# A change to a kernel

A Trainium2 kernel in raw Bass. Each change is traced through the code before it is run; then its result is given, and at the end why.

## The inputs

From the reference program:

~~~python
kernel_name = 'mk_gps_d1_gnn_r8_761aa2'
~~~

The reference program's inputs, by name, type and shape:

~~~text
x: float32 [1250, 512]
src: int32 [20000]
dst: int32 [20000]
L0_gnn_W_self: float32 [512, 512]
L0_gnn_W_neigh: float32 [512, 512]
L0_gnn_b: float32 [512]
L0_mix_Wq: float32 [512, 512]
L0_mix_bq: float32 [512]
L0_mix_Wk: float32 [512, 512]
L0_mix_bk: float32 [512]
L0_mix_Wv: float32 [512, 512]
L0_mix_bv: float32 [512]
L0_mix_Wo: float32 [512, 512]
L0_mix_bo: float32 [512]
L0_mix_bn_scale: float32 [512]
L0_mix_bn_bias: float32 [512]
L0_mix_bn_mean: float32 [512]
L0_mix_bn_var: float32 [512]
L0_ffn_Wq: float32 [512, 512]
L0_ffn_bq: float32 [512]
L0_ffn_Wk: float32 [512, 512]
L0_ffn_bk: float32 [512]
L0_ffn_Wv: float32 [512, 512]
L0_ffn_bv: float32 [512]
L0_ffn_Wo: float32 [512, 512]
L0_ffn_bo: float32 [512]
L0_ffn_g1: float32 [512]
L0_ffn_beta1: float32 [512]
L0_ffn_g2: float32 [512]
L0_ffn_beta2: float32 [512]
L0_ffn_Wg: float32 [512, 8]
L0_ffn_bg: float32 [8]
L0_ffn_W1: float32 [8, 512, 256]
L0_ffn_b1: float32 [8, 256]
L0_ffn_W2: float32 [8, 256, 512]
L0_ffn_b2: float32 [8, 512]
~~~

## The kernel

This version passes the check below. Parts that the changes do not touch are left out, as marked.

~~~python
import concourse.bass as bass
from concourse import mybir
from contextlib import ExitStack
F32 = mybir.dt.float32
F32R = mybir.dt.float32r
BF16 = mybir.dt.bfloat16
F16 = mybir.dt.float16
I32 = mybir.dt.int32
U32 = mybir.dt.uint32
ALU = mybir.AluOpType
ACT = mybir.ActivationFunctionType
AX = mybir.AxisListType
N, D, E = 1250, 512, 20000
P = 128
T = -(-N // P)
NP = T * P
KC = D // P
PIECES = [(0, 512), (512, 1024), (1024, NP)]
COUNT_PIECES = [(0, 512), (512, 1024), (1024, NP + 2)]
CE = 125
CH = E // CE
CP = CH // 2
NH, DH = 8, 64
ZR = 32
NE, HID = 8, 256
UNITS = NH * T
LN_EPS = 1e-5
BIG = 10000.0
def rows(t):
    return min(P, N - t * P)
def cols(t):
    return slice(t * P, t * P + rows(t))
def gps_layer(nc, x, src, dst, w_all, mix_bq, mix_bv, mix_rows, ffn_bq, ffn_bk, ffn_rows,
              wg, bg, b1, b2, out):
    ctx = ExitStack()
    with ctx:
        arena = ctx.enter_context(nc.sbuf_tensor("arena", [P, 212480 // 4], F32))
        base = (nc.sbuf_base - 212480)
        at = [base + (-base) % 32]
        def place(name, shape, dt, offset):
            return nc.alloc_sbuf_tensor_at(name, shape, dt, offset=offset)
        def region(size):
            o = at[0]
            at[0] += -(-size // 32) * 32
            return o
        r_act, r_b, r_w, r_stage = region(40960), region(40960), region(32768), region(8192)
        r_acc, r_rows, r_p, r_over = region(20480), region(12288), region(10240), region(40960)
        def small(name, shape, dt):
            n = 1
            for s in shape[1:]:
                n *= s
            return place(name, shape, dt, region(n * mybir.dt.size(dt)))
        act_h = place("act_h", [P, KC, NP], F32R, r_act)
        act_l = place("act_l", [P, KC, NP], F32R, r_act + 20480)
        context_f = place("context_f", [P, KC, NP], F32, r_act + 20480)
# ... lines 56 to 78 left out
        bv_rep_l = place("bv_rep_l", [P, KC, P], F32R, o); o += 2048
        edge_i = place("edge_i", [CP, 4, CE], I32, o)
        edge_f = place("edge_f", [CP, 4, CE], F32, o + 2016); o += 4032
        work1 = place("work1", [P, D], F32, o); o += 2048
        assert o <= r_over + 40960
        val_h = place("val_h", [P, T, NH, DH + ZR], F32R, r_p)
        val_l = place("val_l", [P, T, NH, DH], F32R, r_p + 30720)
        val_f = place("val_f", [P, T, NH, DH], F32, r_p + 30720)
        stack_x = place("stack_x", [P, 4, NP], F32R, r_acc)
        pr = place("pr", [P, 2, NP], F32, r_w)
        pr_l = place("pr_l", [P, 2, NP], F32R, r_w)
        pr_h = place("pr_h", [P, 2, NP], F32R, r_w + 10240)
        piece_max = place("piece_max", [P, T, 3], F32, r_w + 20480)
        neg_max = place("neg_max", [P, P], F32, r_w + 20608)
        max_parts = place("max_parts", [P, P], F32, r_w + 21120)
        tile_mask = place("tile_mask", [P, T], F32, r_w + 21632)
        tok = place("tok", [P, T, D], F32, r_over)
        hid_h = place("hid_h", [P, 2, 640], F32R, r_over + 30720)
        hid_l = place("hid_l", [P, 2, 640], F32R, r_over + 35840)
        ident = small("ident", [P, P], F32)
        ones = small("ones", [P, P], F32)
        zero16 = small("zero16", [P, D], BF16)
        edge_t = small("edge_t", [CE, 2, CH + 1], F32)
        lohi = small("lohi", [CP, 4], F32)
        mv = small("mv", [P, T, 2], F32)
# ... lines 104 to 141 left out
        qk_dram = nc.dram_tensor("qk_dram", [2, NH, 2, DH, NP], F32, kind="Internal").ap()
        x1_dram = nc.dram_tensor("x1_dram", [N, D], F32, kind="Internal").ap()
        slot = {s: ctx.enter_context(nc.psum_tensor(s, [P, 512 * n], F32))[:, :]
                for s, n in (("W0", 3), ("W1", 3), ("N0", 1), ("N1", 1))}
        def sem(name):
            return ctx.enter_context(nc.semaphore(name))
        filled = {s: sem("filled_" + s) for s in slot}
        drained = {s: sem("drained_" + s) for s in slot}
        jobs, used = {}, {s: 0 for s in slot}
        def book(key, s):
            jobs[key] = (s, used[s])
            used[s] += 1
# ... lines 154 to 183 left out
        pieces_no = [0]
        def book_narrow(key):
            book(key, "N%d" % (pieces_no[0] % 2))
            pieces_no[0] += 1
        def max_tiles(i):
            h, t = divmod(i, T)
            return [(h + 1, a) for a in ([0, 1] if t == 0 else [t + 1] if t < T - 1 else []) if h + 1 < NH]
        def book_maxima(h, t):
            for c in range(len(PIECES)):
                book_narrow(("max", h, t, c))
            if t == T - 1:
                book_narrow(("turn", h))
        for t in range(T):
            book_maxima(0, t)
        for i in range(UNITS):
            book(("ST", i), "W0")
            for h, t in max_tiles(i):
                book_maxima(h, t)
        for h in range(NH):
            book(("AV", h), "W1")
        for t in range(T):
            book(("sa", t), "N%d" % (t % 2))
        for k in range(KC):
            book(("tkT", k), "W%d" % (k % 2))
        book("logits", "W0")
        book("lgrows", "N0")
        book("ohT", "W1")
        for e in range(NE):
            book(("mask", e), "W%d" % (e % 2))
        def wait_filled(eng, key):
            s, n = jobs[key]
            eng.wait_ge(filled[s], n + 1)
            return slot[s]
        def wait_drained(eng, key):
            s, n = jobs[key]
            eng.wait_ge(drained[s], n + 1)
        s_x = [sem("x_in%d" % t) for t in range(T)]
        s_edge, s_const = sem("edges_in"), sem("column_constants_in")
# ... lines 222 to 229 left out
        s_hi = sem("hi_written")
        s_hot = [sem("onehots_ready%d" % i) for i in range(2)]
        s_hotfree = [sem("onehots_used%d" % i) for i in range(2)]
        s_deg = sem("degrees_read")
        s_max, s_exp, s_pfree = sem("mix_max"), sem("mix_exp"), sem("mix_prob_used")
        s_bqp, s_bvr = sem("bq_pair_ready"), sem("bv_rep_ready")
        s_vh, s_vl, s_vpad = sem("v_hi"), sem("v_lo"), sem("v_blocks")
        s_store = [sem("qk_store%d" % i) for i in range(4)]
        s_stack = [sem("stack_in%d" % i) for i in range(3)]
        s_amax = sem("maxima_found")
        s_clear, s_shift, s_ppad = sem("stack_cleared"), sem("maxima_in_stack"), sem("prob_pads")
        s_phi, s_plo, s_av = sem("prob_hi"), sem("prob_lo"), sem("prob_used")
        s_ctx, s_chi, s_clo = sem("context_ready"), sem("context_hi"), sem("context_lo")
        s_spill, s_x1 = sem("x1_stored"), sem("x1_back")
        s_pads, s_mixdone = sem("pads_zeroed"), sem("mix_rows_done")
        s_tok, s_route = sem("tokens_ready"), sem("router_step")
        s_wg, s_b2 = sem("router_weights_in"), sem("b2_in")
        s_gelu, s_hm, s_hh, s_hl = sem("gelu"), sem("hidden_masked"), sem("hidden_hi"), sem("hidden_lo")
        s_hfill = [sem("h_filled%d" % i) for i in range(3)]
        s_y, s_yd, s_hused = sem("y_filled"), sem("y_drained"), sem("hidden_used")
        s_fin, s_out = sem("row_final"), sem("out_stored")
        W_NEIGH, W_SELF, W_QT, W_KT, W_VT, W_MO, W_V, W_Q, W_K, W_O = range(10)
        LAST_USE = {W_NEIGH: ("y", T - 1), W_SELF: ("self", T - 1), W_QT: ("foldM", KC - 1), W_KT: "bt",
                    W_VT: ("foldN", KC - 1), W_MO: "bvo", W_V: ("v", T - 1),
                    W_O: ("sa", T - 1)}
        QK = [(0, 0), (0, 1), (1, 0), (1, 1), (0, 2), (0, 3), (1, 2), (1, 3)]
        LAST_USE[W_Q], LAST_USE[W_K] = ("qk", 5), ("qk", 7)
        Q1, Q2, K1, K2 = range(4)
        def stack(h):
            b = (h + 2) % 3
            return stack_x if b == 2 else big[:, 4 * b:4 * b + 4, :]
        UP, DOWN = 10, 11
        GROUPS = NE // 2 * 2
        n_units = UP + NE
        STEPS = GROUPS * KC
        R_LN = 2 * KC * (GROUPS - 1) + 2
        HT = NP // 2
        PW = HT // 2
        block = ctx.enter_context(nc.Block())
        @block.sync
        def _(sp):
            sp.dma_start(edge_i[:, 0:2, :], src.rearrange("(j p e) -> p j e", j=2, p=CP)).then_inc(s_edge, 16)
            sp.dma_start(edge_i[:, 2:4, :], dst.rearrange("(j p e) -> p j e", j=2, p=CP)).then_inc(s_edge, 16)
            for t in range(T):
                sp.dma_start(acc[0:rows(t), t, :], x[cols(t), :]).then_inc(s_x[t], 16)
            for i, a in enumerate((mix_bq, mix_bv, ffn_bq, ffn_bk)):
                sp.dma_start(cols_c[:, i * KC:(i + 1) * KC], a).then_inc(s_const, 16)
            sp.dma_start(c_b1, b1).then_inc(s_const, 16)
            sp.dma_start(c_bg, bg).then_inc(s_const, 16)
            def unit(u):
                if u:
                    sp.wait_ge(s_split, 2 * u)
                sp.dma_start(stage[:, :, :], w_all[u]).then_inc(s_stage, 16)
            unit(0)
            for i in range(6):
                sp.dma_start(row_c[:, i, :], mix_rows[i:i + 1, :].to_broadcast([P, D])).then_inc(s_rowc, 16)
            for u in range(1, W_Q):
                unit(u)
            sp.wait_ge(s_mixdone, T)
            for i in range(6):
                sp.dma_start(row_c[:, i, :], ffn_rows[i:i + 1, :].to_broadcast([P, D])).then_inc(s_ffnrow, 16)
            for u in (W_Q, W_K):
                unit(u)
            for t in range(T):
                sp.dma_start(x1_dram[cols(t), :], acc[0:rows(t), t, :]).then_inc(s_spill, 16)
            def load_stack(h):
                b, st = (h + 2) % 3, stack(h)
                sp.dma_start(st[:, Q1, :].bitcast(F32), qk_dram[0, h].rearrange("a d n -> (a d) n")).then_inc(s_stack[b], 16)
                for dst_, which, part in ((st[0:DH, Q2, :], 0, 0), (st[0:DH, K1, :], 1, 0),
                                          (st[DH:P, K1, :], 1, 0), (st[0:DH, K2, :], 1, 1)):
                    sp.dma_start(dst_.bitcast(F32), qk_dram[which, h, part]).then_inc(s_stack[b], 16)
# ... lines 301 to 309 left out
                    sp.wait_ge(s_store[2], 64)
                    sp.wait_ge(s_spill, 16 * T)
                    sp.wait_ge(s_rows, 2 * T)
                    load_stack(0)
            for i in range(4):
                sp.wait_ge(s_store[i], 2 * 64)
            unit(W_O)
            for h in range(1, NH):
                if h >= 3:
                    wait_filled(sp, ("ST", (h - 2) * T - 1))
                load_stack(h)
            wait_filled(sp, ("ST", 7 * T - 1))
            for t in range(T):
                sp.dma_start(acc[0:rows(t), t, :], x1_dram[cols(t), :]).then_inc(s_x1, 16)
            sp.wait_ge(s_pads, 1)
            sp.dma_start(wg_f[:, :, 0:NE], wg).then_inc(s_wg, 16)
            wait_filled(sp, ("AV", NH - 1))
            sp.dma_start(b2_f[:, :], b2).then_inc(s_b2, 16)
            unit(UP)
            for u in range(DOWN, n_units):
                unit(u)
            for t in range(T):
                sp.wait_ge(s_fin, t + 1)
                sp.dma_start(out[cols(t), :], tok[0:rows(t), t, :]).then_inc(s_out, 16)
            sp.wait_ge(s_out, 16 * T)
        @block.gpsimd
        def _(pool):
            pool.memset(ident[:, :], 0.0).then_inc(s_setup, 1)
            pool.memset(ones[:, :], 1.0).then_inc(s_setup, 1)
            pool.memset(hot_src[:, :, NP:NP + 2], 1.0).then_inc(s_setup, 1)
            pool.memset(mv[:, :, :], 1.0).then_inc(s_setup, 1)
            pool.wait_ge(s_setup, 4)
            pool.affine_select(out=ident[:, :], in_=ident[:, :], compare_op=ALU.not_equal, fill=1.0,
                               base=0, pattern=[[-1, P]], channel_multiplier=1).then_inc(s_setup, 1)
            pool.iota(tile_lo[:, 0:1], [[0, 1]], 0, P, allow_small_or_imprecise_dtypes=True).then_inc(s_setup, 1)
            pool.iota(tile_lo[:, 1:2], [[0, 1]], P - 1, P, allow_small_or_imprecise_dtypes=True).then_inc(s_setup, 1)
            pool.iota(chunk_no[:, :], [[1, CH]], 0, 0, allow_small_or_imprecise_dtypes=True).then_inc(s_setup, 1)
            pool.iota(iota16[:, :], [[1, NP]], 0, 0, allow_small_or_imprecise_dtypes=True).then_inc(s_setup, 1)
            pool.memset(zero16[:, :], 0.0).then_inc(s_setup, 1)
            pool.iota(iota8[:, :], [[1, NE]], 0, 0, allow_small_or_imprecise_dtypes=True).then_inc(s_setup, 1)
            for b in range(2):
                pool.sem_inc(s_hotfree[b], 1)
            for a in (act_h, act_l):
                pool.memset(a[:, :, N:NP].bitcast(F32), 0.0).then_inc(s_setup, 1)
            for u in range(n_units):
# ... lines 355 to 357 left out
                elif u - 2 in LAST_USE:
                    wait_filled(pool, LAST_USE[u - 2])
                elif u >= 2:
                    n = KC * ((u - 2 - UP) // 2 * 2 + 2)
                    if (u - UP) % 2:
                        pool.wait_ge(s_hused, n)
                    else:
                        r = 2 * n - 1
                        pool.wait_ge(s_hfill[r % 3], r // 3 + 1)
                if u in (W_O, UP):
                    wait_filled(pool, ("AV", NH - 1))
                if u == W_Q:
                    pool.tensor_scalar(stage[:, :, :], stage[:, :, :], DH ** -0.5, None, ALU.mult).then_inc(s_scaled, 1)
                    pool.wait_ge(s_scaled, 1)
                pool.tensor_copy(w_h[:, u % 2], stage[:, :, :]).then_inc(s_split, 1)
                pool.wait_ge(s_split, 2 * u + 1)
                pool.tensor_tensor(w_l[:, u % 2], stage[:, :, :], w_h[:, u % 2].bitcast(F32), ALU.subtract) \
                    .then_inc(s_split, 1)
                if u == W_K:
                    pool.wait_ge(s_split, 2 * (u + 1))
                    for h in range(NH):
                        if h == 0:
                            pool.wait_ge(s_spill, 16 * T)
                            pool.wait_ge(s_rows, 2 * T)
                        elif h < 3:
                            for i in range(4):
                                pool.wait_ge(s_store[i], 2 * 64)
                        else:
                            wait_filled(pool, ("ST", (h - 2) * T - 1))
                        for c, (a, v) in enumerate(((Q2, 0.0), (K2, 1.0))):
                            pool.memset(stack(h)[DH:P, a, :].bitcast(F32), v).then_inc(s_clear, 1)
                            pool.wait_ge(s_clear, 2 * h + c + 1)
        @block.tensor
        def _(pe):
            def begin(key):
                s, n = jobs[key]
                if n:
                    pe.wait_ge(drained[s], n)
                return slot[s]
            def end(ins, key):
                ins.then_inc(filled[jobs[key][0]], 1)
            def weights(u):
                pe.wait_ge(s_split, 2 * (u + 1))
                return w_h[:, u % 2], w_l[:, u % 2]
            def rows_product(out_ap, ah, al, sl, wh, wl, start=True, stop=True):
                steps = [(a, w, k) for k in range(KC) for a, w in ((ah, wh), (ah, wl), (al, wh))]
                for i, (a, w, k) in enumerate(steps):
                    last = pe.matmul(out_ap, a[:, k, sl], w[:, k, :], start=start and i == 0,
                                     stop=stop and i == len(steps) - 1)
                return last
            def feature_product(out_t, wh, wl, m, ah, al, pieces=PIECES):
                for c0, c1 in pieces:
                    steps = [(a, w, k) for k in range(KC) for a, w in ((ah, wh), (al, wh), (ah, wl))]
                    for i, (a, w, k) in enumerate(steps):
                        last = pe.matmul(out_t[:, c0:c1], w[:, k, m], a[:, k, c0:c1],
                                         start=i == 0, stop=i == len(steps) - 1)
                return last
            def transposes(tag, src_rows, ready):
                for k in range(KC):
                    o_ = begin((tag, k))
                    for t in range(T):
                        if k == 0:
                            ready(t)
                        last = pe.transpose(o_[:, cols(t)], src_rows[0:rows(t), t, k * P:(k + 1) * P],
                                            ident[0:rows(t), 0:rows(t)])
                    end(last, (tag, k))
            def chunk(m):
                return slice(m * P, (m + 1) * P)
# ... lines 426 to 531 left out
            def maxima(h, t):
                st = stack(h)
                if t == 0:
                    pe.wait_ge(s_stack[(h + 2) % 3], 80 * (h // 3 + 1))
                    pe.wait_ge(s_clear, 2 * h + 2)
                for c, (c0, c1) in enumerate(PIECES):
                    o_ = begin(("max", h, t, c))
                    pe.matmul(o_[0:rows(t), 0:c1 - c0], st[:, Q1, cols(t)], st[:, K1, c0:c1], start=True, stop=False)
                    end(pe.matmul(o_[0:rows(t), 0:c1 - c0], st[:, Q2, cols(t)], st[:, K2, c0:c1], start=False,
                                  stop=True), ("max", h, t, c))
                if t == T - 1:
                    o_ = begin(("turn", h))
                    pe.wait_ge(s_amax, h + 1)
                    end(pe.transpose(o_[:, 0:P], neg_max[:, :], ident[:, :]), ("turn", h))
            def shifted_scores(i):
                h, t = divmod(i, T)
                st = stack(h)
                if t == 0:
                    pe.wait_ge(s_shift, h + 1)
                o_ = begin(("ST", i))
                for c0, c1 in PIECES:
                    pe.matmul(o_[0:rows(t), c0:c1], st[:, K1, cols(t)], st[:, Q1, c0:c1], start=True, stop=False)
                    last = pe.matmul(o_[0:rows(t), c0:c1], st[:, K2, cols(t)], st[:, Q2, c0:c1], start=False, stop=True)
                end(last, ("ST", i))
            def values(i):
                h, t = divmod(i, T)
                r = rows(t)
                if t == 0:
                    begin(("AV", h))
                if i == 0:
                    pe.wait_ge(s_vl, T)
                    pe.wait_ge(s_vpad, 1)
                    pe.wait_ge(s_ppad, 2)
                o_ = slot["W1"]
                pe.wait_ge(s_phi, i + 1)
                for a, b in ((val_h, pr_h), (val_l, pr_h), (val_h, pr_l)):
                    if b is pr_l:
                        pe.wait_ge(s_plo, i + 1)
                    for c0, c1 in PIECES:
                        last = pe.matmul(o_[0:DH if a is val_l else DH + ZR, c0:c1], a[0:r, t, h, :],
                                         b[0:r, i % 2, c0:c1],
                                         start=t == 0 and a is val_h and b is pr_h,
                                         stop=t == T - 1 and b is pr_l)
                if t == T - 1:
                    end(last, ("AV", h))
                else:
                    last.then_inc(s_av, 1)
            for t in range(T):
                maxima(0, t)
            for i in range(UNITS + 1):
                if i < UNITS:
                    shifted_scores(i)
                    for h, t in max_tiles(i):
                        maxima(h, t)
                if i:
                    values(i - 1)
            pe.wait_ge(s_clo, NH)
            wh, wl = weights(W_O)
            for t in range(T):
                end(rows_product(begin(("sa", t))[0:rows(t), :], act_h, act_l, cols(t), wh, wl),
                    ("sa", t))
            transposes("tkT", tok, lambda t: pe.wait_ge(s_tok, t + 1))
            for k in range(KC):
                wait_drained(pe, ("tkT", k))
            pe.wait_ge(s_route, 2)
            end(feature_product(begin("logits"), wg_h, wg_l, slice(0, P), act_h, act_l), "logits")
            o_ = begin("lgrows")
            wait_drained(pe, "logits")
            for t in range(T):
                last = pe.transpose(o_[0:rows(t), t * NE:(t + 1) * NE], lg_t[:, cols(t)], ident[0:NE, 0:NE])
            end(last, "lgrows")
            o_ = begin("ohT")
# ... lines 604 to 613 left out
            for s in slot:
                pe.wait_ge(drained[s], used[s])
            def up(n):
                g, j = divmod(n, KC)
                q, half = divmod(g, 2)
                wh, wl = weights(UP + 2 * q)
                for p in range(2):
                    r = 2 * n + p
                    if r >= 3:
                        pe.wait_ge(s_gelu, r - 2)
                    c0 = half * HT + p * PW
                    last = feature_product(hbank[r % 3], wh, wl, chunk(j), act_h[:, :, c0:c0 + PW],
                                           act_l[:, :, c0:c0 + PW], pieces=[(0, PW)])
                    last.then_inc(s_hfill[r % 3], 1)
# ... lines 628 to 654 left out
        def _(act):
            ln_no = [0]
            def sqrt_of_variance(t0=0, t1=T):
                ln_no[0] += 1
                act.wait_ge(s_var, ln_no[0])
                act.activation(rs[:, t0:t1], ve[:, t0:t1], ACT.Sqrt).then_inc(s_sqrt, 1)
            def hi(key, out_ap, in_of, bias=None):
                o_ = wait_filled(act, key)
                if bias is None:
                    act.activation(out_ap, in_of(o_), ACT.Copy).then_inc(s_hi, 1)
                else:
                    act.activation(out_ap, in_of(o_), ACT.Identity, bias=bias).then_inc(s_hi, 1)
            def context_hi(h):
                p0 = h % 2 * DH
                act.wait_ge(s_ctx, h + 1)
                act.activation(act_h[p0:p0 + DH, h // 2, 0:N], context_f[p0:p0 + DH, h // 2, 0:N], ACT.Copy) \
                   .then_inc(s_chi, 1)
            sqrt_of_variance()
            for k in range(KC):
                hi(("xT", k), act_h[:, k, 0:N], lambda o_: o_[:, 0:N])
            for t in range(T):
                hi(("y", t), y_h[0:rows(t), t, :], lambda o_: o_[0:rows(t), :])
            for t in range(T):
                o_ = wait_filled(act, ("hist", t))
                if t:
                    act.wait_ge(s_deg, t)
                    wait_filled(act, ("AT", t - 1))
                act.activation(counts[:, :], o_[:, 0:NP + 2], ACT.Copy).then_inc(drained["W0"], 1)
                if t:
                    wait_filled(act, ("agg", t - 1))
# ... lines 685 to 725 left out
            for i in range(UNITS):
                h, t = divmod(i, T)
                r = rows(t)
                o_ = wait_filled(act, ("ST", i))
                if i >= 2:
                    if (i - 2) % T == T - 1:
                        wait_filled(act, ("AV", (i - 2) // T))
                    else:
                        act.wait_ge(s_av, i - 1 - (i - 1) // T)
                act.activation(pr[0:r, i % 2, 0:N], o_[0:r, 0:N], ACT.Exp).then_inc(drained["W0"], 1)
                wait_drained(act, ("ST", i))
                act.activation(pr_h[0:r, i % 2, 0:N], pr[0:r, i % 2, 0:N], ACT.Copy).then_inc(s_phi, 1)
                if t == 2 and h:
                    context_hi(h - 1)
            context_hi(NH - 1)
            sqrt_of_variance()
            for k in range(KC):
                hi(("tkT", k), act_h[:, k, 0:N], lambda o_: o_[:, 0:N])
            for e in range(NE):
                o_ = wait_filled(act, ("mask", e))
                act.activation(mask[:, e, :], o_[:, 0:NP], ACT.Copy).then_inc(drained[jobs[("mask", e)][0]], 1)
            hbank = [slot["W1"][:, 1024:1536], slot["N0"], slot["N1"]]
            for r in range(2 * STEPS + 1):
                if r < 2 * STEPS:
# ... lines 750 to 757 left out
                if r:
# ... lines 759 to 762 left out
                    act.activation(hid_h[:, (q_ // 2) % 2, (q_ % 2) * PW:(q_ % 2 + 1) * PW],
                                   tmp[:, 1, (q_ % 2) * PW:(q_ % 2 + 1) * PW], ACT.Copy).then_inc(s_hh, 1)
                if r == R_LN:
                    sqrt_of_variance(0, T // 2)
            sqrt_of_variance(T // 2, T)
        @block.vector
        def _(dve):
            chain, his, sq = [0], [0], [0]
            def step(ins):
                ins.then_inc(s_step, 1)
                chain[0] += 1
                dve.wait_ge(s_step, chain[0])
            def lo(key, out_ap, in_of, hi_ap, bias=None):
                o_ = slot[jobs[key][0]]
                his[0] += 1
                dve.wait_ge(s_hi, his[0])
                if bias is None:
                    ins = dve.tensor_tensor(out_ap, in_of(o_), hi_ap.bitcast(F32), ALU.subtract)
                else:
                    ins = dve.scalar_tensor_tensor(out_ap, in_of(o_), bias, hi_ap.bitcast(F32), ALU.add,
                                                   ALU.subtract)
                ins.then_inc(drained[jobs[key][0]], 1)
            def inverse_root(var, root, out_ap, work):
                step(dve.reciprocal(out_ap, root))
                step(dve.tensor_tensor(work, out_ap, out_ap, ALU.mult))
                step(dve.tensor_tensor(work, work, var, ALU.mult))
                step(dve.tensor_scalar(work, work, -0.5, 1.5, ALU.mult, ALU.add))
                step(dve.tensor_tensor(out_ap, out_ap, work, ALU.mult))
            def moments(t, row_ap):
                step(dve.bn_stats(st6[0:rows(t), 0, :], row_ap))
                step(dve.bn_aggr(mv[0:rows(t), t, :], st6[0:rows(t), 0, :]))
            def variances(t0=0, t1=T):
                dve.tensor_scalar(ve[:, t0:t1], mv[:, t0:t1, 1], LN_EPS, None, ALU.add).then_inc(s_var, 1)
                sq[0] += 1
            def finish_moments(t0=0, t1=T, begun=False):
                if not begun:
                    variances(t0, t1)
                dve.wait_ge(s_var, sq[0])
                dve.wait_ge(s_sqrt, sq[0])
                inverse_root(ve[:, t0:t1], rs[:, t0:t1], rs[:, t0:t1], nr[:, t0:t1])
            def normalise(out_ap, in_ap, t):
                r = rows(t)
                return dve.tensor_scalar(out_ap, in_ap, mv[0:r, t, 0:1], rs[0:r, t:t + 1], ALU.subtract, ALU.mult)
            def scaled_norm(a, t, gain, offset):
                r = rows(t)
                step(dve.scalar_tensor_tensor(a[0:r, t, :], a[0:r, t, :], mv[0:r, t, 0:1], gain, ALU.subtract, ALU.mult))
                return dve.scalar_tensor_tensor(a[0:r, t, :], a[0:r, t, :], rs[0:r, t:t + 1], offset, ALU.mult, ALU.add)
# ... lines 810 to 815 left out
            for j in range(4):
                dve.tensor_scalar(diag[:, j, :], ident[0:CP, 0:CP], lohi[:, j:j + 1], None, ALU.mult).then_inc(s_dg, 1)
            o_ = wait_filled(dve, "edges")
            step(dve.memset(edge_t[:, :, CH:CH + 1], -1.0))
            dve.tensor_copy(edge_t[:, :, 0:CH], o_[0:CE, 0:2 * CH].rearrange("p (a c) -> p a c", a=2)) \
               .then_inc(drained["N0"], 1)
            o_ = wait_filled(dve, "ranges")
            step(dve.tensor_scalar(cover2[:, :], o_[0:T, 0:CH], tile_lo[:, 1:2], None, ALU.is_le))
# ... lines 824 to 830 left out
            step(dve.tensor_scalar(span[:, 2:3], span[:, 0:1], 1.0, None, ALU.add))
            dve.tensor_tensor(span[:, 1:2], span[:, 1:2], span[:, 2:3], ALU.max).then_inc(drained["N1"], 1)
            wait_drained(dve, "ranges")
            dve.tensor_copy(span_i[:, :], span[:, 0:2]).then_inc(s_span, 1)
# ... lines 835 to 851 left out
            def finish_tile(t):
                r = rows(t)
                own = work1[0:r, :]
                o_ = wait_filled(dve, ("self", t))
                dve.tensor_tensor(own, o_[0:r, :], row_c[0:r, 0, :], ALU.add).then_inc(drained["N0"], 1)
                wait_drained(dve, ("self", t))
                o_ = wait_filled(dve, ("agg", t))
                dve.scalar_tensor_tensor(own, o_[0:r, :], rdeg[0:r, t:t + 1], own, ALU.mult, ALU.add) \
                   .then_inc(drained["N1"], 1)
                wait_drained(dve, ("agg", t))
            dve.wait_ge(s_rowc, 96)
# ... lines 863 to 904 left out
            dve.wait_ge(s_bqp, 1)
            dve.tensor_tensor(bq_pair[:, :, 1], c_mbq, bq_pair[:, :, 0].bitcast(F32), ALU.subtract).then_inc(s_bqp, 1)
            for k in range(KC):
                dve.tensor_scalar(bv_rep_h[:, k, :], ones[:, :], c_mbv[:, k:k + 1], None, ALU.mult).then_inc(s_bvr, 1)
                dve.wait_ge(s_bvr, 2 * k + 1)
                dve.scalar_tensor_tensor(bv_rep_l[:, k, :], ones[:, :], c_mbv[:, k:k + 1],
                                         bv_rep_h[:, k, :].bitcast(F32), ALU.mult, ALU.subtract).then_inc(s_bvr, 1)
            dve.tensor_scalar(c_fbq, c_fbq, DH ** -0.5, None, ALU.mult).then_inc(s_bq8, 1)
            for m in range(KC):
                lo(("foldM", m), fold_l[:, m, :], lambda o_: o_[:, :], fold_h[:, m, :])
            o_ = wait_filled(dve, "bt")
            dve.tensor_reduce(bt[:, :], o_[:, 0:2 * KC].rearrange("p (m b) -> p m b", b=2), AX.X, ALU.add) \
               .then_inc(drained["N0"], 1)
            for m in range(KC):
                if m == 0:
                    wait_drained(dve, "bt")
                lo(("tT", m), big[:, KC + m, :], lambda o_: o_[:, 0:NP], big[:, m, :], bias=bt[:, m:m + 1])
            def column_sums(t):
                r = rows(t)
                dve.wait_ge(s_exp, t + 1)
                step(dve.reciprocal(zt[0:r, t:t + 1], z_mix[0:r, t:t + 1]))
                if t == 0:
                    ins = dve.tensor_scalar(col_acc[0:r, 0:N], prob[0:r, t % 2, 0:N], zt[0:r, t:t + 1], None, ALU.mult)
                else:
                    ins = dve.scalar_tensor_tensor(col_acc[0:r, 0:N], prob[0:r, t % 2, 0:N], zt[0:r, t:t + 1],
                                                   col_acc[0:r, 0:N], ALU.mult, ALU.add)
                ins.then_inc(s_pfree, 1)
                dve.wait_ge(s_pfree, t + 1)
            for t in range(T):
                r = rows(t)
                o_ = wait_filled(dve, ("score", t))
                dve.tensor_reduce(nmax[0:r, t:t + 1], o_[0:r, 0:N], AX.X, ALU.max, negate=True).then_inc(s_max, 1)
                dve.wait_ge(s_exp, t + 1)
                dve.wait_ge(s_max, t + 1)
                dve.engine_nop().then_inc(drained[jobs[("score", t)][0]], 1)
                column_sums(t)
            for m in range(KC):
                lo(("foldN", m), fold_l[:, m, :], lambda o_: o_[:, :], fold_h[:, m, :])
            o_ = wait_filled(dve, "bvo")
            dve.tensor_copy(row_c[:, 3, :], o_[:, :]).then_inc(drained["N0"], 1)
            wait_drained(dve, "bvo")
            o_ = wait_filled(dve, "colsum")
# ... lines 947 to 952 left out
            dve.tensor_tensor(cfac[0:last_r, T - 1:T], o_[0:last_r, T - 1:T], zt[0:last_r, T - 1:T], ALU.mult) \
               .then_inc(drained["N1"], 1)
            wait_drained(dve, "colsum")
            for t in range(T):
                r = rows(t)
                o_ = wait_filled(dve, ("o", t))
                own = work1[0:r, :]
                dve.tensor_tensor(own, o_[0:r, :], row_c[0:r, 3, :], ALU.add).then_inc(drained[jobs[("o", t)][0]], 1)
                wait_drained(dve, ("o", t))
                step(dve.scalar_tensor_tensor(own, own, cfac[0:r, t:t + 1], row_c[0:r, 1, :], ALU.mult, ALU.mult))
# ... lines 963 to 974 left out
            dve.wait_ge(s_ffnrow, 96)
            dve.memset(val_h[:, :, :, DH:DH + ZR].bitcast(F32), 1.0).then_inc(s_vpad, 1)
            def value_lo(t):
                dve.wait_ge(s_vh, t + 1)
                dve.tensor_tensor(val_l[0:rows(t), t, :, :], val_f[0:rows(t), t, :, :], val_h[0:rows(t), t, :, 0:DH].bitcast(F32), ALU.subtract) \
                   .then_inc(s_vl, 1)
            for t in range(T):
                r = rows(t)
                o_ = wait_filled(dve, ("v", t))
                dve.tensor_tensor(val_f[0:r, t, :, :], o_[0:r, :].rearrange("p (h d) -> p h d", h=NH),
                                  row_c[0:r, 0, :].rearrange("p (h d) -> p h d", h=NH), ALU.add) \
                   .then_inc(drained[jobs[("v", t)][0]], 1)
                if t:
                    value_lo(t - 1)
            value_lo(T - 1)
            for i, (which, k) in enumerate(QK):
                if i >= 4:
                    dve.wait_ge(s_store[i % 4], 64)
                c = 2 * KC + which * KC + k
                lo(("qk", i), big[:, KC + i % KC, :], lambda o_: o_[:, 0:NP], big[:, i % KC, :], bias=cols_c[:, c:c + 1])
            dve.memset(pr_l[:, :, N:NP].bitcast(F32), 0.0).then_inc(s_ppad, 1)
            dve.memset(pr_h[:, :, N:NP].bitcast(F32), 0.0).then_inc(s_ppad, 1)
            step(dve.memset(piece_max[:, :, :], 0.0))
            step(dve.memset(neg_max[:, :], 0.0))
            step(dve.tensor_tensor(tile_mask[:, :], ident[:, DH:DH + T], ident[:, 96:96 + T], ALU.add))
            def maxima(h, t):
                r = rows(t)
                for c, (c0, c1) in enumerate(PIECES):
                    o_ = wait_filled(dve, ("max", h, t, c))
                    dve.tensor_reduce(piece_max[0:r, t, c:c + 1], o_[0:r, 0:min(c1, N) - c0], AX.X, ALU.max) \
                       .then_inc(drained[jobs[("max", h, t, c)][0]], 1)
                if t == T - 1:
                    for c in range(2):
                        wait_drained(dve, ("max", h, t, 1 + c))
                    if h:
                        dve.wait_ge(s_shift, h)
                    step(dve.tensor_reduce(neg_max[:, DH:DH + T], piece_max[:, :, :], AX.X, ALU.max, negate=True))
                    dve.tensor_reduce(neg_max[:, 96:96 + T], piece_max[:, :, :], AX.X, ALU.max, negate=True) \
                       .then_inc(s_amax, 1)
            def shift(h):
                o_ = wait_filled(dve, ("turn", h))
                parts = max_parts[DH:P, :]
                step(dve.tensor_copy(parts.bitcast(F32R), o_[DH:P, 0:P]))
                dve.tensor_tensor(max_parts[96:P, :], o_[96:P, 0:P], max_parts[96:P, :], ALU.subtract) \
                   .then_inc(drained[jobs[("turn", h)][0]], 1)
                wait_drained(dve, ("turn", h))
                dve.tensor_tensor(stack(h)[DH:P, Q2, :].rearrange("p (t q) -> p t q", t=T),
                                  parts.unsqueeze(1).to_broadcast([DH, T, P]),
                                  tile_mask[DH:P, :].unsqueeze(2).to_broadcast([DH, T, P]), ALU.mult) \
                   .then_inc(s_shift, 1)
            def context(h):
                p0 = h % 2 * DH
                o_ = wait_filled(dve, ("AV", h))
                c_ = context_f[p0:p0 + DH, h // 2, 0:N]
                for p1 in (p0, p0 + ZR):
                    step(dve.reciprocal(context_f[p1:p1 + ZR, h // 2, 0:N], o_[DH:DH + ZR, 0:N]))
                dve.tensor_tensor(c_, o_[0:DH, 0:N], c_, ALU.mult).then_inc(drained["W1"], 1)
                wait_drained(dve, ("AV", h))
                dve.engine_nop().then_inc(s_ctx, 1)
            def context_lo(h):
                p0 = h % 2 * DH
                dve.wait_ge(s_chi, h + 1)
                dve.tensor_tensor(act_l[p0:p0 + DH, h // 2, 0:N], context_f[p0:p0 + DH, h // 2, 0:N],
                                  act_h[p0:p0 + DH, h // 2, 0:N].bitcast(F32), ALU.subtract) \
                   .then_inc(s_clo, 1)
            for t in range(T):
                maxima(0, t)
            shift(0)
            for i in range(UNITS):
                h, t = divmod(i, T)
                r = rows(t)
                for a, b in max_tiles(i):
                    maxima(a, b)
                if t == 0 and h:
                    context(h - 1)
                dve.wait_ge(s_phi, i + 1)
                dve.tensor_tensor(pr_l[0:r, i % 2, 0:N], pr[0:r, i % 2, 0:N], pr_h[0:r, i % 2, 0:N].bitcast(F32),
                                  ALU.subtract).then_inc(s_plo, 1)
                if t == T - 2 and h + 1 < NH:
                    shift(h + 1)
                if t == 3 and h:
                    context_lo(h - 1)
            dve.memset(wg_f[:, :, :], 0.0).then_inc(s_pads, 1)
            context(NH - 1)
            context_lo(NH - 1)
            dve.wait_ge(s_wg, 16)
            dve.tensor_copy(wg_h[:, :, :], wg_f[:, :, :]).then_inc(s_route, 1)
            dve.wait_ge(s_route, 1)
            dve.tensor_tensor(wg_l[:, :, :], wg_f[:, :, :], wg_h[:, :, :].bitcast(F32), ALU.subtract).then_inc(s_route, 1)
            dve.wait_ge(s_b2, 16)
            dve.tensor_copy(b2_h[:, :], b2_f[:, :]).then_inc(s_route, 1)
            dve.wait_ge(s_route, 3)
            dve.tensor_tensor(b2_l[:, :], b2_f[:, :], b2_h[:, :].bitcast(F32), ALU.subtract).then_inc(s_route, 1)
            for e in range(NE):
                dve.tensor_scalar(sel[:, e, :], ones[0:NE, :], ident[0:NE, e:e + 1], None, ALU.mult).then_inc(s_route, 1)
            dve.wait_ge(s_x1, 16 * T)
            for t in range(T):
# ... lines 1072 to 1075 left out
                o_ = wait_filled(dve, ("sa", t))
                dve.tensor_tensor(tok[0:r, t, :], o_[0:r, :], own, ALU.add).then_inc(drained[jobs[("sa", t)][0]], 1)
                wait_drained(dve, ("sa", t))
            for t in range(T):
# ... lines 1080 to 1086 left out
            o_ = wait_filled(dve, "logits")
            dve.tensor_scalar(lg_t[:, :], o_[0:NE, 0:NP], c_bg, None, ALU.add).then_inc(drained["W0"], 1)
            o_ = wait_filled(dve, "lgrows")
            step(dve.tensor_copy(lg[:, 0:T - 1, :], o_[:, 0:(T - 1) * NE].rearrange("p (t e) -> p t e", e=NE)))
            dve.tensor_copy(lg[0:last_r, T - 1, :], o_[0:last_r, (T - 1) * NE:T * NE]).then_inc(drained["N0"], 1)
            wait_drained(dve, "lgrows")
            for t in range(T):
# ... lines 1094 to 1099 left out
            o_ = wait_filled(dve, "ohT")
            dve.tensor_copy(oh_t[:, 0:N], o_[0:NE, 0:N]).then_inc(drained["W1"], 1)
            for s in ("W0", "W1"):
                dve.wait_ge(drained[s], used[s])
            def fold_in(i, half):
                t = half * (T // 2) + i
                r = rows(t)
                dve.tensor_tensor(tok[0:r, t, :], ybank[i][0:r, :], tok[0:r, t, :], ALU.add).then_inc(s_yd, 1)
            def finish_rows(t):
                r = rows(t)
                scaled_norm(tok, t, row_c[0:r, 4, :], acc[0:r, t, :]).then_inc(s_fin, 1)
            ybank = [slot["W0"][:, 0:512], slot["W0"][:, 512:1024], slot["W0"][:, 1024:1536],
                     slot["W1"][:, 0:512], slot["W1"][:, 512:1024]]
            for r in range(2 * STEPS + 1):
                if r < 2 * STEPS:
# ... lines 1115 to 1121 left out
                    dve.tensor_tensor(tmp[:, 1, (r % 2) * PW:(r % 2 + 1) * PW], tmp[:, 0, (r % 2) * PW:(r % 2 + 1) * PW],
                                      mask[:, e, c0:c0 + PW], ALU.mult).then_inc(s_hm, 1)
                if r:
                    q_ = r - 1
                    sl = slice((q_ % 2) * PW, (q_ % 2 + 1) * PW)
                    dve.wait_ge(s_hh, q_ + 1)
                    dve.tensor_tensor(hid_l[:, (q_ // 2) % 2, sl], tmp[:, 1, sl],
                                      hid_h[:, (q_ // 2) % 2, sl].bitcast(F32), ALU.subtract).then_inc(s_hl, 1)
                if 2 <= r < 2 + T:
                    t = r - 2
# ... lines 1132 to 1155 left out
_INS = ["x", "src", "dst", "w_all", "mix_bq", "mix_bv", "mix_rows", "ffn_bq", "ffn_bk", "ffn_rows",
        "wg", "bg", "b1", "b2"]
def kernel(**inputs):
# ... lines 1159 to 1162 left out
    def chunked(w):
        return np.ascontiguousarray(w.reshape(KC, P, -1).transpose(1, 0, 2))
    def column(b):
        return np.ascontiguousarray(b.reshape(-1, P).T)
# ... lines 1167 to 1185 left out
    for name in _INS:
        arrays[name] = np.ascontiguousarray(arrays[name])
        args.append(nc.dram_tensor("in_" + name, arrays[name].shape, mybir.dt.from_np(arrays[name].dtype),
                                   kind="ExternalInput").ap())
    args.append(nc.dram_tensor("out_rows", (N, D), F32, kind="ExternalOutput").ap())
# ... lines 1191 to 1194 left out
~~~

## The check

Each version is built for the chip and then run in the instruction-level simulator with its race detector on. The run must end, and the outputs must be finite and agree with the reference within bounds. A version can fail by a data race, a semaphore race, a deadlock, NaN or inf, wrong values, a read of memory that it has not written, or a refusal by the build. The simulator fills memory that was never written with NaN and refuses most reads of bytes that still belong to an earlier tile.

## Change 1, to the kernel above

~~~diff
--- before.py
+++ after.py
@@ -85,13 +85,15 @@
         val_l = place("val_l", [P, T, NH, DH], F32R, r_p + 30720)
         val_f = place("val_f", [P, T, NH, DH], F32, r_p + 30720)
         stack_x = place("stack_x", [P, 4, NP], F32R, r_acc)
+        sums = [place("sums%d" % i, [P, NP], F32, o) for i, o in enumerate((r_b, r_b + 20480, r_acc))]
         pr = place("pr", [P, 2, NP], F32, r_w)
         pr_l = place("pr_l", [P, 2, NP], F32R, r_w)
         pr_h = place("pr_h", [P, 2, NP], F32R, r_w + 10240)
         piece_max = place("piece_max", [P, T, 3], F32, r_w + 20480)
         neg_max = place("neg_max", [P, P], F32, r_w + 20608)
-        max_parts = place("max_parts", [P, P], F32, r_w + 21120)
-        tile_mask = place("tile_mask", [P, T], F32, r_w + 21632)
+        inverse = place("inverse", [P, P], F32, r_w + 21120)
+        row_parts = place("row_parts", [P, P], F32, r_w + 21632)
+        tile_mask = place("tile_mask", [P, T], F32, r_w + 22144)
         tok = place("tok", [P, T, D], F32, r_over)
         hid_h = place("hid_h", [P, 2, 640], F32R, r_over + 30720)
         hid_l = place("hid_l", [P, 2, 640], F32R, r_over + 35840)
@@ -193,12 +195,19 @@
                 book_narrow(("max", h, t, c))
             if t == T - 1:
                 book_narrow(("turn", h))
+        def book_divisors(h, t):
+            for key in {1: [("divisors", h)], 2: [("inverse", h)], 3: [("spread", h, c) for c in range(3)]}.get(t, []):
+                book_narrow(key)
         for t in range(T):
             book_maxima(0, t)
         for i in range(UNITS):
             book(("ST", i), "W0")
             for h, t in max_tiles(i):
                 book_maxima(h, t)
+            if i >= T:
+                book_divisors(i // T - 1, i % T)
+        for t in range(1, 4):
+            book_divisors(NH - 1, t)
         for h in range(NH):
             book(("AV", h), "W1")
         for t in range(T):
@@ -236,7 +245,7 @@
         s_vh, s_vl, s_vpad = sem("v_hi"), sem("v_lo"), sem("v_blocks")
         s_store = [sem("qk_store%d" % i) for i in range(4)]
         s_stack = [sem("stack_in%d" % i) for i in range(3)]
-        s_amax = sem("maxima_found")
+        s_amax, s_spread = sem("maxima_found"), sem("inverses_in_stack")
         s_clear, s_shift, s_ppad = sem("stack_cleared"), sem("maxima_in_stack"), sem("prob_pads")
         s_phi, s_plo, s_av = sem("prob_hi"), sem("prob_lo"), sem("prob_used")
         s_ctx, s_chi, s_clo = sem("context_ready"), sem("context_hi"), sem("context_lo")
@@ -316,9 +325,9 @@
             unit(W_O)
             for h in range(1, NH):
                 if h >= 3:
-                    wait_filled(sp, ("ST", (h - 2) * T - 1))
+                    sp.wait_ge(s_ctx, h - 2)
                 load_stack(h)
-            wait_filled(sp, ("ST", 7 * T - 1))
+            sp.wait_ge(s_ctx, 7)
             for t in range(T):
                 sp.dma_start(acc[0:rows(t), t, :], x1_dram[cols(t), :]).then_inc(s_x1, 16)
             sp.wait_ge(s_pads, 1)
@@ -364,8 +373,10 @@
                     else:
                         r = 2 * n - 1
                         pool.wait_ge(s_hfill[r % 3], r // 3 + 1)
-                if u in (W_O, UP):
+                if u == W_O:
                     wait_filled(pool, ("AV", NH - 1))
+                if u == UP:
+                    pool.wait_ge(s_ctx, NH)
                 if u == W_Q:
                     pool.tensor_scalar(stage[:, :, :], stage[:, :, :], DH ** -0.5, None, ALU.mult).then_inc(s_scaled, 1)
                     pool.wait_ge(s_scaled, 1)
@@ -383,7 +394,7 @@
                             for i in range(4):
                                 pool.wait_ge(s_store[i], 2 * 64)
                         else:
-                            wait_filled(pool, ("ST", (h - 2) * T - 1))
+                            pool.wait_ge(s_ctx, h - 2)
                         for c, (a, v) in enumerate(((Q2, 0.0), (K2, 1.0))):
                             pool.memset(stack(h)[DH:P, a, :].bitcast(F32), v).then_inc(s_clear, 1)
                             pool.wait_ge(s_clear, 2 * h + c + 1)
@@ -576,6 +587,25 @@
                     end(last, ("AV", h))
                 else:
                     last.then_inc(s_av, 1)
+            def divisors(h, t):
+                st, raw = stack(h), sums[(h + 2) % 3]
+                if t == 1:
+                    o_ = begin(("divisors", h))
+                    wait_drained(pe, ("AV", h))
+                    for j in range(T):
+                        last = pe.matmul(o_[0:rows(j), j:j + 1], raw[DH:DH + ZR, cols(j)], ident[DH:DH + ZR, DH:DH + 1],
+                                         start=True, stop=True)
+                    end(last, ("divisors", h))
+                if t == 2:
+                    o_ = begin(("inverse", h))
+                    wait_drained(pe, ("divisors", h))
+                    end(pe.transpose(o_[:, 0:P], inverse[:, :], ident[:, :]), ("inverse", h))
+                if t == 3:
+                    for c, (c0, c1) in enumerate(PIECES):
+                        o_ = begin(("spread", h, c))
+                        pe.wait_ge(s_spread, h + 1)
+                        end(pe.matmul(o_[:, 0:c1 - c0], st[DH:P, K2, 0:P], st[DH:P, Q2, c0:c1], start=True, stop=True),
+                            ("spread", h, c))
             for t in range(T):
                 maxima(0, t)
             for i in range(UNITS + 1):
@@ -585,6 +615,10 @@
                         maxima(h, t)
                 if i:
                     values(i - 1)
+                if T <= i < UNITS:
+                    divisors(i // T - 1, i % T)
+            for t in range(1, 4):
+                divisors(NH - 1, t)
             pe.wait_ge(s_clo, NH)
             wh, wl = weights(W_O)
             for t in range(T):
@@ -664,6 +698,9 @@
                     act.activation(out_ap, in_of(o_), ACT.Copy).then_inc(s_hi, 1)
                 else:
                     act.activation(out_ap, in_of(o_), ACT.Identity, bias=bias).then_inc(s_hi, 1)
+            def sums_out(h):
+                o_ = wait_filled(act, ("AV", h))
+                act.activation(sums[(h + 2) % 3][0:DH + ZR, 0:N], o_[0:DH + ZR, 0:N], ACT.Copy).then_inc(drained["W1"], 1)
             def context_hi(h):
                 p0 = h % 2 * DH
                 act.wait_ge(s_ctx, h + 1)
@@ -735,8 +772,11 @@
                 act.activation(pr[0:r, i % 2, 0:N], o_[0:r, 0:N], ACT.Exp).then_inc(drained["W0"], 1)
                 wait_drained(act, ("ST", i))
                 act.activation(pr_h[0:r, i % 2, 0:N], pr[0:r, i % 2, 0:N], ACT.Copy).then_inc(s_phi, 1)
-                if t == 2 and h:
+                if t == 0 and h:
+                    sums_out(h - 1)
+                if t == 5 and h:
                     context_hi(h - 1)
+            sums_out(NH - 1)
             context_hi(NH - 1)
             sqrt_of_variance()
             for k in range(KC):
@@ -996,6 +1036,7 @@
             dve.memset(pr_h[:, :, N:NP].bitcast(F32), 0.0).then_inc(s_ppad, 1)
             step(dve.memset(piece_max[:, :, :], 0.0))
             step(dve.memset(neg_max[:, :], 0.0))
+            step(dve.memset(inverse[:, :], 0.0))
             step(dve.tensor_tensor(tile_mask[:, :], ident[:, DH:DH + T], ident[:, 96:96 + T], ALU.add))
             def maxima(h, t):
                 r = rows(t)
@@ -1011,25 +1052,37 @@
                     step(dve.tensor_reduce(neg_max[:, DH:DH + T], piece_max[:, :, :], AX.X, ALU.max, negate=True))
                     dve.tensor_reduce(neg_max[:, 96:96 + T], piece_max[:, :, :], AX.X, ALU.max, negate=True) \
                        .then_inc(s_amax, 1)
+            def rows_to_stack(h, key):
+                o_ = wait_filled(dve, key)
+                parts = row_parts[DH:P, :]
+                step(dve.tensor_copy(parts.bitcast(F32R), o_[DH:P, 0:P]))
+                dve.tensor_tensor(row_parts[96:P, :], o_[96:P, 0:P], row_parts[96:P, :], ALU.subtract) \
+                   .then_inc(drained[jobs[key][0]], 1)
+                wait_drained(dve, key)
+                return dve.tensor_tensor(stack(h)[DH:P, Q2, :].rearrange("p (t q) -> p t q", t=T),
+                                         parts.unsqueeze(1).to_broadcast([DH, T, P]),
+                                         tile_mask[DH:P, :].unsqueeze(2).to_broadcast([DH, T, P]), ALU.mult)
             def shift(h):
-                o_ = wait_filled(dve, ("turn", h))
-                parts = max_parts[DH:P, :]
-                step(dve.tensor_copy(parts.bitcast(F32R), o_[DH:P, 0:P]))
-                dve.tensor_tensor(max_parts[96:P, :], o_[96:P, 0:P], max_parts[96:P, :], ALU.subtract) \
-                   .then_inc(drained[jobs[("turn", h)][0]], 1)
-                wait_drained(dve, ("turn", h))
-                dve.tensor_tensor(stack(h)[DH:P, Q2, :].rearrange("p (t q) -> p t q", t=T),
-                                  parts.unsqueeze(1).to_broadcast([DH, T, P]),
-                                  tile_mask[DH:P, :].unsqueeze(2).to_broadcast([DH, T, P]), ALU.mult) \
-                   .then_inc(s_shift, 1)
+                rows_to_stack(h, ("turn", h)).then_inc(s_shift, 1)
+            def inverses(h):
+                o_ = wait_filled(dve, ("divisors", h))
+                for c in (DH, 96):
+                    step(dve.reciprocal(inverse[:, c:c + T - 1], o_[:, 0:T - 1]))
+                    last = dve.reciprocal(inverse[0:last_r, c + T - 1:c + T], o_[0:last_r, T - 1:T])
+                    if c == DH:
+                        step(last)
+                last.then_inc(drained[jobs[("divisors", h)][0]], 1)
+            def spread(h):
+                rows_to_stack(h, ("inverse", h)).then_inc(s_spread, 1)
             def context(h):
                 p0 = h % 2 * DH
-                o_ = wait_filled(dve, ("AV", h))
-                c_ = context_f[p0:p0 + DH, h // 2, 0:N]
-                for p1 in (p0, p0 + ZR):
-                    step(dve.reciprocal(context_f[p1:p1 + ZR, h // 2, 0:N], o_[DH:DH + ZR, 0:N]))
-                dve.tensor_tensor(c_, o_[0:DH, 0:N], c_, ALU.mult).then_inc(drained["W1"], 1)
-                wait_drained(dve, ("AV", h))
+                for c, (c0, c1) in enumerate(PIECES):
+                    c1 = min(c1, N)
+                    o_ = wait_filled(dve, ("spread", h, c))
+                    dve.tensor_tensor(context_f[p0:p0 + DH, h // 2, c0:c1], sums[(h + 2) % 3][0:DH, c0:c1],
+                                      o_[0:DH, 0:c1 - c0], ALU.mult).then_inc(drained[jobs[("spread", h, c)][0]], 1)
+                for c in (1, 2):
+                    wait_drained(dve, ("spread", h, c))
                 dve.engine_nop().then_inc(s_ctx, 1)
             def context_lo(h):
                 p0 = h % 2 * DH
@@ -1043,20 +1096,21 @@
             for i in range(UNITS):
                 h, t = divmod(i, T)
                 r = rows(t)
+                for s, stage_of in ((2, inverses), (3, spread), (4, context)):
+                    if t == s and h:
+                        stage_of(h - 1)
                 for a, b in max_tiles(i):
                     maxima(a, b)
-                if t == 0 and h:
-                    context(h - 1)
                 dve.wait_ge(s_phi, i + 1)
                 dve.tensor_tensor(pr_l[0:r, i % 2, 0:N], pr[0:r, i % 2, 0:N], pr_h[0:r, i % 2, 0:N].bitcast(F32),
                                   ALU.subtract).then_inc(s_plo, 1)
                 if t == T - 2 and h + 1 < NH:
                     shift(h + 1)
-                if t == 3 and h:
+                if t == 6 and h:
                     context_lo(h - 1)
             dve.memset(wg_f[:, :, :], 0.0).then_inc(s_pads, 1)
-            context(NH - 1)
-            context_lo(NH - 1)
+            for stage_of in (inverses, spread, context, context_lo):
+                stage_of(NH - 1)
             dve.wait_ge(s_wg, 16)
             dve.tensor_copy(wg_h[:, :, :], wg_f[:, :, :]).then_inc(s_route, 1)
             dve.wait_ge(s_route, 1)
~~~

### Trace

1. The hunks, in order.
- Placement: `sums[0..2]` (F32, 5120 B per partition) at `r_b`, `r_b + 20480`, `r_acc`; `inverse`, `row_parts`, `tile_mask` at `r_w + 21120 / 21632 / 22144`.
- Booking: five more N0/N1 jobs per head (`divisors`, `inverse`, three `spread`).
- New semaphore `s_spread`.
- SP: `load_stack(h)` waits `s_ctx >= h - 2`; the `acc` reload waits `s_ctx >= 7`.
- Pool: unit `UP` waits `s_ctx >= 8`; the stack memsets wait `s_ctx >= h - 2`.
- PE: `divisors(h, t)` at t = 1, 2, 3 of the next head, plus a tail.
- ACT: `sums_out` now drains W1; `context_hi` moves to t = 5.
- DVE: memset of `inverse`; `rows_to_stack`, `inverses`, `spread`, new `context`, at t = 2, 3, 4; `context_lo` at t = 6.

2. What does `sums` overlay? `stack(h)` with b = 0, 1 is `big[:, 0:4]`, `big[:, 4:8]`, 4 × 5120 = 20480 B each; b = 2 is `stack_x` at `r_acc`. The placement of `big` is left out; 8 × 5120 = 40960 B equals the size of `r_b`. On that reading `sums[(h + 2) % 3]` is the Q1 plane of head h's own stack. `sums_out(h)` waits for `("AV", h)`. The Trainium skill, "PSUM — Partial Sum Buffer", states that matmuls start and complete in program order, so every `ST` and `max` read of Q1 for head h has ended by then. Q2 and K2 start at +5120 and +15360 and are untouched.

3. Does the N-slot order agree across booking, PE and DVE? Booking and PE, i = 11: max(2,2)×3, divisors(0). i = 12: max(2,3)×3, inverse(0). i = 13: max(2,4)×3, spread(0)×3. i = 14: max(2,5)×3. DVE: i = 11 maxima; i = 12 `inverses(0)` then maxima; i = 13 `spread(0)` then maxima; i = 14 `context(0)` then maxima. The sequences match, and DVE alone drains N0 and N1 here. i = 71..73 has no maxima: divisors(6), inverse(6), spread(6)×3, drained at 72, 73, 74. The tail for head 7 has the same order on all three.

4. A wait cycle? i = 10: ACT does Exp, Copy, then `sums_out(0)`, which needs `values(9)`; that needs `s_plo >= 10` from DVE's i = 9 and DVE's maxima drains at i = 10, none of which need `sums_out`. i = 11: `values(10)` does `begin(("AV", 1))`, released by `sums_out(0)`; `wait_drained(pe, ("AV", 0))` is then already met. i = 12: max piece 1 shares a slot with divisors(0) and needs `inverses(0)`, which DVE reaches after `s_phi >= 12`. i = 13: `s_spread >= 1` comes from `spread(0)`, needing only the transpose of i = 12. ACT's `context_hi(0)` at i = 15 needs `context(0)` from DVE's i = 14; `context_lo(0)` at i = 16 follows it. Each of these waits points backwards.

5. Stack refill. h = 3: `s_ctx >= 1` arrives at i = 14; `maxima(3, 0)` runs at i = 20. h = 7: `s_ctx >= 5` at i = 54, needed at i = 60. The nop that increments `s_ctx` follows `wait_drained` of spreads 1 and 2; spread 0 shares its slot with spread 2, so the count covers it. Thus the DVE reads of `sums` and the PE reads of Q2 and K2 precede both the DMA and the pool memsets. Head 6 has b = 8 % 3 = 2, the last user of `r_acc`, and `s_ctx >= 7` is `context(6)`: the constant fits. `drained["W1"]` changes hands from DVE to ACT and back only across a PE `begin`.

6. `divisors`, t = 1. lhsT `raw[64:96, cols(j)]`, rhs `ident[64:96, 64:65]`: both F32, both starting at partition 64, output from partition 0. The rhs is the unit vector on row 64, so column j holds the denominators of tile j. `sums_out` wrote rows 0:96, columns 0:1250, and `cols(9)` ends at 1250. Ten `start=True` matmuls share one bank; the same PSUM page says such a start clears bits, not data, and nothing accumulates here. The Trainium skill's warning there about row tiles writing one bank is met by `begin`: the bank's previous job is drained first, and the neighbouring matmuls write W1, W0 or the other N bank.

7. `inverses`. It reads `o_[:, 0:9]` (128 rows each) and `o_[0:98, 9:10]`, exactly what was written (1250 − 1152 = 98). It writes columns 64..73 and 96..105; the rest stays 0 from `memset(inverse)`. The transpose waits `wait_drained(pe, ("divisors", h))`, incremented by the last reciprocal after three `step`s. The next head's overwrite comes after DVE waited for `("inverse", h)` filled. Each denominator includes exp(0) = 1, so the reciprocals are finite.

8. `spread`. Transposed rows 64..73 and 96..105 carry the inverses; `rows_to_stack` keeps the rounded part in the first group and the remainder in the second, and `tile_mask` selects tile t's columns. K2 rows 64:128 still hold the pool's 1.0, since `load_stack` writes only `st[0:DH, K2, :]`. The matmul (F32R × F32R, K = 64 from partition 64, widths 512, 512, 256) sums hi + lo on all 128 partitions. The overwrite of Q2 waits for `("inverse", h)`, later on PE than all `ST` of head h.

9. Shared `row_parts`: can a write overtake the previous final read? shift(1) before i = 10, then spread(0) at 13: PE waited `s_shift >= 2` at `ST` 10 before filling inverse(0). spread(0), then shift(2) at 18: PE waited `s_spread >= 1` before filling turn(2). Both chains order the accesses.

10. `context`. One SBUF input `sums[0:64]`, one PSUM input `o_[0:64]`, output at p0 = 0 or 64; widths 512, 512, 226. The Trainium skill, "VectorE: DVE Perf Modes", restricts differing starts among two SBUF inputs, and there is one. ACT's write of `sums` reaches it through drained W1 → PE → filled spread. The product is numerator × inverse, the old quotient.

11. `r_w` and the tail. `tile_mask` ends at 22144 + 40 = 22184 < 32768. `UP` now waits for `context(7)`, after the last use of `inverse`, `row_parts` and `tile_mask`. `W_O` still waits only for `("AV", 7)`, and `memset(wg_f)` precedes head 7's division; the placements of `w_h`, `w_l` and `wg_f` are left out.

12. Weighing. No printed line shows a race, a cycle, an unwritten read or an illegal operand. The riskiest new access is the refill of a stack over `sums` and Q2, closed by `sp.wait_ge(s_ctx, h - 2)` and `pool.wait_ge(s_ctx, h - 2)`. The remaining risk lies in the unseen placements and in the build's treatment of the one-column F32 matmul. The forecast is a pass.

Verdict before the run: it passes the check (chance of passing: 73 in 100).

### Result

The version passed the check.

## Why change 1 passed

A near version failed with a data race:

~~~text
RaceCondition: Single-core race (core 0)
WRITE(w_l_58) without proper synchronization with prior op READ(inverse_90) which is PE instruction #4272, but this WRITE is only synchronized with PE instructions through #4261.
Prior Instruction I-5438 :  PE Matmult wait:S[drained_N1]>=173 out=[dt.float32@N0_set:[[512, 128], [1, 128]]] in=[dt.float32@ident_96_set:[[128, 128], [1, 128]], dt.float32@inverse_90_set:[[128, 128], [1, 128]]] start_tensor_calc=True stop_tensor_calc=True is_transpose=True tile_size=(128, 128) tile_position=(0, 0)  update:S[filled_N0]++1
[cut]
~~~

From that version to this one:

~~~diff
--- before.py
+++ after.py
@@ -374,6 +374,8 @@
                         r = 2 * n - 1
                         pool.wait_ge(s_hfill[r % 3], r // 3 + 1)
-                if u in (W_O, UP):
+                if u == W_O:
                     wait_filled(pool, ("AV", NH - 1))
+                if u == UP:
+                    pool.wait_ge(s_ctx, NH)
                 if u == W_Q:
                     pool.tensor_scalar(stage[:, :, :], stage[:, :, :], DH ** -0.5, None, ALU.mult).then_inc(s_scaled, 1)
~~~

The change adds uses of the `r_w` region after `("AV", NH - 1)` is filled. The tail `for t in range(1, 4): divisors(NH - 1, t)` transposes `inverse` at `r_w + 21120`, and DVE then uses `row_parts` and `tile_mask`. Pool's weight split writes `w_h[:, u % 2]` and `w_l[:, u % 2]`, and the message shows that `w_l` overlaps `inverse`.

The near version kept `if u in (W_O, UP): wait_filled(pool, ("AV", NH - 1))`. That wait sufficed in the original kernel, which had no `inverse`. In the near version the message reports `WRITE(w_l_58)` synchronized with PE only through #4261, while the transpose reading `inverse_90` is #4272. The writer is unit `UP`: only its wait differs, and `W_O` keeps the same wait in the version that passes.

The passing line is `if u == UP: pool.wait_ge(s_ctx, NH)`. The eighth increment follows `context(7)`, which waits for the filled `spread` jobs. Those matmuls wait for `s_spread`, which follows the filled transpose and comes from the last reader of `row_parts` and `tile_mask`.

The rule is in the Trainium skill, "Trainium Architecture — The Big Picture": engines synchronize only through semaphores, so an overwrite must wait for the last reader. `W_O = 9` writes half 1 and `UP = 10` half 0; the clean run indicates that half 1 misses `inverse`. A run on a chip: not run.

The trace in hindsight. The forecast was right. Step 11 named the line the near run proves necessary: "`UP` now waits for `context(7)`". It never showed that `w_l` overlays `inverse`, because that placement is left out; the message supplies it. Step 12 ranked the stack refill as riskiest rather than this overwrite. Step 2 inferred the placement of `big` from sizes, and step 7 used `last_r` = 98, whose definition is left out. In the simulator the pass settles the `W_O` wait, `memset(wg_f)`, the overlay of `sums`, and the build's acceptance of the one-column F32 matmul.

To carry over. When a change adds later readers of a buffer placed by offset in a region that another engine reuses, find every writer that reuses the buffer's bytes and check that its wait now covers the new last reader, including the tail after the loop.
